# A change to a kernel

A Trainium2 kernel in raw Bass. Each change is traced through the code before it is run; then its result is given, and at the end why.

## The inputs

From the reference program:

~~~python
kernel_name = 'mk_dlrm_tower_d1_rec_r8_1d3df1'
~~~

The reference program's inputs, by name, type and shape:

~~~text
dense_ctx: float32 [1024, 16]
ids: int32 [1024, 39]
tbl_0: float32 [125000, 16]
tbl_1: float32 [125000, 16]
tbl_2: float32 [1000, 16]
tbl_3: float32 [1250, 16]
tbl_4: float32 [12500, 16]
tbl_5: float32 [1250, 16]
tbl_6: float32 [12500, 16]
tbl_7: float32 [12500, 16]
tbl_8: float32 [125000, 16]
tbl_9: float32 [125000, 16]
tbl_10: float32 [1000, 16]
tbl_11: float32 [125000, 16]
tbl_12: float32 [125000, 16]
tbl_13: float32 [1000, 16]
tbl_14: float32 [1250, 16]
tbl_15: float32 [125000, 16]
tbl_16: float32 [1000, 16]
tbl_17: float32 [1250, 16]
tbl_18: float32 [12500, 16]
tbl_19: float32 [12500, 16]
tbl_20: float32 [12500, 16]
tbl_21: float32 [1250, 16]
tbl_22: float32 [1250, 16]
tbl_23: float32 [1250, 16]
tbl_24: float32 [1250, 16]
tbl_25: float32 [12500, 16]
tbl_26: float32 [12500, 16]
tbl_27: float32 [12500, 16]
tbl_28: float32 [12500, 16]
tbl_29: float32 [1250, 16]
tbl_30: float32 [1000, 16]
tbl_31: float32 [1250, 16]
tbl_32: float32 [12500, 16]
tbl_33: float32 [1250, 16]
tbl_34: float32 [12500, 16]
tbl_35: float32 [1250, 16]
tbl_36: float32 [12500, 16]
tbl_37: float32 [12500, 16]
tbl_38: float32 [1000, 16]
W_top1: float32 [400, 512]
b_top1: float32 [512]
W_top2: float32 [512, 256]
b_top2: float32 [256]
W_top3: float32 [256, 1]
L0_rec_f0: float32 [1521, 128]
L0_rec_f1: float32 [4992, 128]
L0_rec_f2: float32 [4992, 128]
~~~

## The kernel

This version passes the check below. Parts that the changes do not touch are left out, as marked.

~~~python
import numpy as np
import concourse.bass as bass
from concourse import mybir
from concourse.alu_op_type import AluOpType as ALU
from contextlib import ExitStack
FP32 = mybir.dt.float32
F32R = mybir.dt.float32r
INT32 = mybir.dt.int32
ACT = mybir.ActivationFunctionType
AX = mybir.AxisListType
P = 128
B, F, D, M, DENSE = 1024, 39, 16, 128, 16
H1, H2 = 512, 256
GROUPS = B // P
TILES = D
TQ = 4
QUADS = TILES // TQ
COLS = TQ * P
ROT = F // 2 + 1
RPC = 3
CHUNKS = -(-ROT // RPC)
FPB = 4
BANKS = -(-F // FPB)
RING = 4
SLOTS = TILES * BANKS
ACT_BANKS = ((1, 4, 6, 9), (1, 4, 6, 9))
BLK = 8
NBLK = P // BLK
NARR = 8
FX = F + 1
ALL_QUADS = GROUPS * QUADS
HALF = D // 2
XW = RPC * F + 1
def bank_features(u):
    return range(FPB * u, min(F, FPB * u + FPB))
def features_of(act, i, u=BANKS):
    return sum(len(bank_features(k)) for k in range(u) if (k in ACT_BANKS[i % 2]) == act)
def features_before(act, i, u=0):
    return sum(features_of(act, k) for k in range(i)) + (features_of(act, i, u) if u else 0)
NA, ND = features_before(True, TILES), features_before(False, TILES)
SUMS = max(features_of(True, i) for i in range(2)) + 2
def halvings(n):
    steps, left = [], []
    while n > 1:
        steps.append((0, n // 2, n // 2))
        if n % 2:
            left.append(n - 1)
        n //= 2
    while len(left) > 1:
        steps.append((0, left.pop(), 1))
    return steps if left else steps[:-1], (left or [1])[0]
def steps_before(i):
    return sum(len(halvings(features_of(True, k) + 2)[0]) for k in range(i))
QSLOTS = TQ * BANKS
T_AT, XT_AT = -16, -14
Z_AT = [-4 + 4 * c for c in range(CHUNKS)]
HI_AT = [at + 2 for at in Z_AT]
LO_AT = [at + 3 for at in Z_AT]
L0_AT = [at + 9 for at in Z_AT]
X1H_AT, X1L_AT, S0_AT = L0_AT[-1] + 1, L0_AT[-1] + 2, L0_AT[-1] + 4
DT_SLOT = 18
P2_SLOT = [27 + 4 * t for t in range(NBLK)]
S2_SLOT, S2_PER_SLOT = 114, 2
MLP1_SLOT, MLP2_SLOT, MLP3_SLOT = 140, 148, 154
S0_COPY_SLOT = 149
XP0_AT = [XT_AT - QSLOTS + 1 + k for k in range(QUADS - 1)]
XP_SLOT = [94 + 4 * q for q in range(QUADS)]
GATHER_LAST, GATHER_FROM = 8, 11
GATHER_TILES = GATHER_LAST + TILES - GATHER_FROM
def rows_of(c):
    return F * min(RPC, ROT - RPC * c)
def slabs_of(c):
    return min(RPC, ROT - RPC * c)
def build(nc, ids, dense, tables, w0, w1, w2, wt1, bt1, wt2, bt2, wt3, c_ident, c_sel, c_mask, y):
    ctx = ExitStack()
    with ctx:
        def sb(name, shape, dt=FP32):
            return ctx.enter_context(nc.sbuf_tensor(name, shape, dt))
        def pb(name, shape):
            return ctx.enter_context(nc.psum_tensor(name, shape, FP32))
        def sem(name):
            return ctx.enter_context(nc.semaphore(name))
        ident = sb("ident", [P, P])
# ... lines 84 to 93 left out
        ids_all = sb("ids_all", [P, GROUPS, F], INT32)
        xg = sb("xg", [P, F * D])
        xp = sb("xp", [P, 2, D, XW])
        xt = sb("xt", [2 * F, COLS])
        x_rot = sb("x_rot", [RPC * F, CHUNKS, COLS])
        z_hi = sb("z_hi", [RPC * F, 2, COLS], F32R)
        z_lo = sb("z_lo", [RPC * F, 2, COLS], F32R)
        x1_hi = sb("x1_hi", [M, 2, COLS], F32R)
        x1_lo = sb("x1_lo", [M, 2, COLS], F32R)
# ... lines 103 to 106 left out
        p2 = sb("p2", [M, FX, P])
        s0_acc = sb("s0_acc", [M, P])
        s0_quad = sb("s0_quad", [M, P])
        s0_in = sb("s0_in", [M, P])
        s2_in = sb("s2_in", [M, P])
        dense_sb = sb("dense_sb", [P, DENSE])
        dense_t = sb("dense_t", [P, P])
        h1 = sb("h1", [P, H1 // P, P])
        h2 = sb("h2", [P, H2 // P, P])
        y_sb = sb("y_sb", [1, P])
        w1_stage = p2[:, 0:F, :].rearrange("g f m -> g (f m)")
        z0 = parts[0:RPC * F].rearrange("p a s m -> p (a s m)")[:, 0:CHUNKS * COLS].rearrange("p (c n) -> p c n", n=COLS)
        va, vb, vs = x2[0:RPC * F, 0:CHUNKS, :], x2[0:RPC * F, CHUNKS:2 * CHUNKS, :], x2r[0:RPC * F, 0:CHUNKS, :]
        w0_twice = nc.dram_tensor("w0_twice", (2, F, 2 * F, M), FP32).ap()
        xt_rows = nc.dram_tensor("xt_rows", (2 * F, COLS), FP32).ap()
        x0_rows = nc.dram_tensor("x0_rows", (P, D, FX), FP32).ap()
        u_ps = [pb(f"u_ps{i}", [P, FPB * M]) for i in range(RING)]
        a_ps = pb("a_ps", [P, COLS])
        z_ps = pb("z_ps", [P, COLS])
        x1_ps = pb("x1_ps", [M, COLS])
        post_ps = pb("post_ps", [P, 512])
# ... lines 128 to 135 left out
        dense_in = sem("dense_in")
        gathered = sem("gathered")
        x0_rows_in = sem("x0_rows_in")
        blk_in = sem("blk_in")
        rot_in = [sem(f"rot_in{c}") for c in range(CHUNKS)]
        x2r_in0 = [sem("x2r_in0")]
        x2r_in1 = [sem(f"x2r_in1_{n}") for n in range(NARR)]
        y_out = sem("y_out")
        xt_rows_in = sem("xt_rows_in")
        zeroed = sem("zeroed")
        blk_zeroed = sem("blk_zeroed")
        v_prep = sem("v_prep")
# ... lines 148 to 150 left out
        w1_bank_ready = sem("w1_bank_ready")
        w1_lo_ready = sem("w1_lo_ready")
        xp_ready = sem("xp_ready")
        xt_ready = sem("xt_ready")
        xt_copied = sem("xt_copied")
        z_ready = sem("z_ready")
        z_hi_ready = sem("z_hi_ready")
        z_lo_ready = sem("z_lo_ready")
        l0_done = sem("l0_done")
        x1_hi_ready = sem("x1_hi_ready")
        x1_lo_ready = sem("x1_lo_ready")
        s0_reduced = sem("s0_reduced")
        s0_added = sem("s0_added")
        s0_in_ready = sem("s0_in_ready")
        u_ready = sem("u_ready")
# ... lines 166 to 168 left out
        x2_ready = sem("x2_ready")
        p2_ready = sem("p2_ready")
        p2_copied = sem("p2_copied")
        s2_ready = sem("s2_ready")
        s2_copied = sem("s2_copied")
        dt_ready = sem("dt_ready")
# ... lines 175 to 178 left out
        h2_copied = sem("h2_copied")
        y_ready = sem("y_ready")
        y_copied = sem("y_copied")
        block = ctx.enter_context(nc.Block())
        def reach(eng, s, value):
            if value > 0:
                eng.wait_ge(s, value)
        def due(j, s, at):
            if (s - at) % QSLOTS:
                return None
            m = (s - at) // QSLOTS + 1
            n = j * QUADS + m
            if m < 0 or n >= ALL_QUADS:
                return None
            return n, m % QUADS, j + m // QUADS
        def chunk_due(j, s, ats):
            for c, at in enumerate(ats):
                if due(j, s, at):
                    return (c, *due(j, s, at))
            return None
        def before_group0():
            return range(min(T_AT, Z_AT[0]) - QSLOTS, 0)
        def by_vector(j, i):
            return j == GROUPS - 1 and i == TILES - 1
        def add_up(eng, j, i):
            s = parts[:, i % 2]
            eng.wait_ge(act_part, j * NA + features_before(True, i + 1))
            eng.wait_ge(dve_part, j * ND + features_before(False, i + 1))
            steps, left = halvings(features_of(True, i) + 2)
            done = j * steps_before(TILES) + steps_before(i)
            for n, (to, of, count) in enumerate(steps):
                if n:
                    eng.wait_ge(add_step, done + n)
                eng.tensor_tensor(s[:, to:to + count], s[:, to:to + count], s[:, of:of + count],
                                  ALU.add).then_inc(add_step, 1)
            eng.wait_ge(add_step, done + len(steps))
            if i == 0:
                reach(eng, x2r_in0[0], j * NBLK * 16)
            if i == TILES // 2:
                for arrived in x2r_in1:
                    reach(eng, arrived, j * NBLK // NARR * 16)
            eng.tensor_tensor(x2[:, i, :], s[:, 0, :], s[:, left, :], ALU.add).then_inc(x2_ready, 1)
        @block.sync
        def _(sp):
# ... lines 223 to 243 left out
                sp.dma_start(wt3_sb[:], wt3.rearrange("(k p) n -> p (k n)", p=P)).then_inc(mlp_in, 16)
                sp.dma_start(bt1_sb[:], bt1.rearrange("(k p) -> p k", p=P)).then_inc(mlp_in, 16)
                sp.dma_start(bt2_sb[:], bt2.rearrange("(k p) -> p k", p=P)).then_inc(mlp_in, 16)
            def rotate(n):
                sp.wait_ge(xt_copied, n + 1)
                reach(sp, z_ready, CHUNKS * n)
                sp.dma_start(xt_rows, xt[:]).then_inc(xt_rows_in, 16)
                sp.wait_ge(xt_rows_in, 16 * (n + 1))
                for c in range(CHUNKS):
                    stretches = bass.AP(tensor=xt_rows.tensor, offset=xt_rows.offset + RPC * c * COLS,
                                        ap=[[COLS, slabs_of(c)], [COLS, F], [1, COLS]])
                    sp.dma_start(x_rot[0:rows_of(c), c, :], stretches).then_inc(rot_in[c], 16)
            def regroup(half, arrived):
                rows = BLK * HALF
                for t in range(NBLK):
                    sp.dma_start(x2r[half * rows:(half + 1) * rows, t, :],
                                 x2[BLK * t:BLK * (t + 1), half * HALF:(half + 1) * HALF, :]
                                 ).then_inc(arrived[t * len(arrived) // NBLK], 16)
            def blocks(g):
                sp.wait_ge(xp_ready, QUADS * (g + 1))
                reach(sp, blk_in, BLK * 2 * 16 * g)
                sp.dma_start(x0_rows, xp[:, g % 2, :, XW - FX:XW]).then_inc(x0_rows_in, 16)
                sp.wait_ge(x0_rows_in, 16 * (g + 1))
                reach(sp, p2_ready, NBLK * g)
                for half in range(2):
                    for b in range(BLK):
                        row = (half * BLK + b) * HALF
                        sp.dma_start(blk[row:row + HALF, :, FX * b:FX * (b + 1)],
                                     x0_rows.rearrange("(t b) d f -> b d t f", b=BLK)[b, half * HALF:(half + 1) * HALF]
                                     ).then_inc(blk_in, 16)
            def store_y(g):
                sp.wait_ge(y_copied, g + 1)
                sp.dma_start(y[bass.ts(g, P), :].rearrange("b n -> n b"), y_sb[:]).then_inc(y_out, 16)
            def last_half(g):
                sp.wait_ge(x2_ready, (g + 1) * TILES)
                reach(sp, p2_ready, NBLK * g)
                regroup(1, x2r_in1)
            rotate(0)
            rotate(1)
            sp.wait_ge(blk_zeroed, 1)
            for j in range(GROUPS):
                if j > 0:
                    last_half(j - 1)
                if j > 1:
                    store_y(j - 2)
                if QUADS * j + 2 < ALL_QUADS:
                    rotate(QUADS * j + 2)
                reach(sp, dt_ready, j)
                sp.dma_start(dense_sb[:], dense[bass.ts(j, P), :]).then_inc(dense_in, 16)
                rotate(QUADS * j + 3)
                sp.wait_ge(x2_ready, j * TILES + TILES // 2)
                reach(sp, p2_ready, NBLK * j)
                regroup(0, x2r_in0)
                blocks(j)
                for m in (4, 5):
                    if QUADS * j + m < ALL_QUADS:
                        rotate(QUADS * j + m)
            last_half(GROUPS - 1)
            store_y(GROUPS - 2)
            store_y(GROUPS - 1)
            sp.wait_ge(y_out, 16 * GROUPS)
        @block.gpsimd
        def _(pool):
            def gathers(g, first, last):
                if first == 0:
                    reach(pool, xp_ready, QUADS * g)
                for f in range(first, last):
                    pool.indirect_dma_start(xg[:, D * f:D * (f + 1)], None, tables[f],
                                            bass.IndirectOffsetOnAxis(ap=ids_all[:, g, f:f + 1], axis=0)).then_inc(gathered, 16)
            def spread(n):
                return min(F, -(-F * n // GATHER_TILES))
            pool.wait_ge(ids0_in, 16)
            gathers(0, 0, F)
            pool.wait_ge(ids_in, 16)
            gathers(1, 0, spread(TILES - GATHER_FROM))
            pool.wait_ge(v_prep, CHUNKS + 2)
            for j in range(GROUPS):
                for i in range(TILES):
                    if i < GATHER_LAST and j + 1 < GROUPS:
                        n = i + TILES - GATHER_FROM
                        gathers(j + 1, spread(n), spread(n + 1))
                    if i >= GATHER_FROM and j + 2 < GROUPS:
                        n = i - GATHER_FROM
                        gathers(j + 2, spread(n), spread(n + 1))
                    if not by_vector(j, i):
                        add_up(pool, j, i)
        @block.tensor
        def _(pe):
            def transpose_x0(n, q, g):
                pe.wait_ge(xp_ready, n + 1)
                reach(pe, z_ready, CHUNKS * n)
                for r in range(TQ):
                    last = pe.transpose(a_ps[0:RPC * F, r * P:(r + 1) * P],
                                        xp[:, g % 2, q * TQ + r, 0:RPC * F], ident[:])
                last.then_inc(xt_ready, 1)
            def layer0(n, q, c):
                if c == 0:
                    reach(pe, x1_hi_ready, n)
                    reach(pe, x1_lo_ready, n)
                    reach(pe, s0_reduced, n)
                rows, k = rows_of(c), (CHUNKS * q + c) % 2
                if n == 0:
                    pe.wait_ge(z_ready, c + 1)
                    pe.matmul(x1_ps[:], vs[0:rows, c, :], z0[0:rows, c, :],
                              start=(c == 0), stop=(c == CHUNKS - 1)).then_inc(l0_done, 1)
                    return
                pe.wait_ge(z_hi_ready, CHUNKS * (n - 1) + c + 1)
                pe.wait_ge(z_lo_ready, CHUNKS * (n - 1) + c + 1)
                terms = ((v_hi, z_hi), (v_lo, z_hi), (v_hi, z_lo))
                for i, (v, zz) in enumerate(terms):
                    last = pe.matmul(x1_ps[:], v[0:rows, c, :], zz[0:rows, k, :],
                                     start=(c == 0 and i == 0), stop=(c == CHUNKS - 1 and i == 2))
                last.then_inc(l0_done, 1)
            def layer1(j, i, u):
# ... lines 358 to 375 left out
                for k, (x1, w) in enumerate(terms):
                    last = pe.matmul(out, x1[:, q % 2, r * P:(r + 1) * P], w[:, cols], start=(k == 0), stop=(k == 2))
                last.then_inc(u_ready, 1)
            def post(g, s, banks=(post_ps,)):
                if s == DT_SLOT:
                    pe.wait_ge(dense_in, 16 * (g + 1))
                    pe.matmul(post_ps[0:DENSE, 384:512], dense_sb[:], ident[:], start=True, stop=True).then_inc(dt_ready, 1)
                if s in P2_SLOT:
                    t = P2_SLOT.index(s)
                    if t == 0:
                        pe.wait_ge(x2r_in0[0], NBLK * 16 * (g + 1))
                        pe.wait_ge(blk_in, BLK * 2 * 16 * (g + 1))
                        pe.wait_ge(dt_copied, g + 1)
# ... lines 389 to 392 left out
                    pe.matmul(banks[t % len(banks)][:, 0:BLK * FX], x2r[:, t, :], blk[:, t, :],
                              start=True, stop=True).then_inc(p2_ready, 1)
                first = (s - S2_SLOT) * S2_PER_SLOT
                if 0 <= first < F:
                    if first == 0:
                        pe.wait_ge(p2_copied, NBLK * (g + 1))
                    for f in range(first, min(F, first + S2_PER_SLOT)):
                        last = pe.matmul(post_ps[:, 0:P], w2_sb[:, f, :], p2[:, f, :], start=(f == 0), stop=(f == F - 1))
                    if f == F - 1:
                        last.then_inc(s2_ready, 1)
                if MLP1_SLOT <= s < MLP1_SLOT + H1 // P:
                    n = s - MLP1_SLOT
# ... lines 405 to 420 left out
                if s == MLP3_SLOT:
                    pe.wait_ge(h2_copied, (g + 1) * (H2 // P))
                    for k in range(H2 // P):
                        last = pe.matmul(post_ps[0:1, 0:P], wt3_sb[:, k:k + 1], h2[:, k, :],
                                         start=(k == 0), stop=(k == H2 // P - 1))
                    last.then_inc(y_ready, 1)
            def ahead(j, s):
                if due(j, s, T_AT):
                    transpose_x0(*due(j, s, T_AT))
                if chunk_due(j, s, L0_AT):
                    c, n, q, _ = chunk_due(j, s, L0_AT)
                    layer0(n, q, c)
            pe.wait_ge(ident_in, 16)
            pe.wait_ge(v_prep, CHUNKS + 2)
            for s in before_group0():
                ahead(0, s)
            pe.wait_ge(v_hi_ready, 1)
            pe.wait_ge(v_lo_ready, 1)
            pe.wait_ge(w1_hi_ready, BANKS)
            pe.wait_ge(w1_lo_ready, BANKS)
            pe.wait_ge(w2_in, 16)
            pe.wait_ge(mlp_in, 16 * 6)
# ... lines 443 to 453 left out
        @block.scalar
        def _(act):
            act.dma_start(w1_stage, w1.rearrange("(f g) m -> g f m", g=M)).then_inc(w1_in, 16)
            def permute_x0(g, q):
                act.wait_ge(gathered, 16 * F * (g + 1))
                reach(act, xt_ready, QUADS * (g - 1))
                reach(act, dve_part, ND * (g - 1))
                reach(act, act_part, NA * (g - 1))
                reach(act, x0_rows_in, 16 * (g - 1))
                act.activation(xp[:, g % 2, TQ * q:TQ * (q + 1), 0:RPC * F].rearrange("p d (r f) -> p d r f", f=F),
                               xg[:].rearrange("p (f d) -> p d f", d=D)[:, TQ * q:TQ * (q + 1), :].unsqueeze(2).broadcast_to([P, TQ, RPC, F]),
                               ACT.Copy).then_inc(xp_ready, 1)
            def ahead(j, s):
                if due(j, s, XT_AT):
                    n, q, _ = due(j, s, XT_AT)
                    act.wait_ge(xt_ready, n + 1)
                    reach(act, xt_rows_in, 16 * n)
                    act.activation(xt[:], a_ps[0:2 * F, :], ACT.Copy).then_inc(xt_copied, 1)
                if chunk_due(j, s, HI_AT) and chunk_due(j, s, HI_AT)[1] > 0:
                    c, n, q, _ = chunk_due(j, s, HI_AT)
                    rows, k = rows_of(c), (CHUNKS * q + c) % 2
                    act.wait_ge(z_ready, CHUNKS * n + c + 1)
                    reach(act, l0_done, CHUNKS * n + c - 1)
                    act.activation(z_hi[0:rows, k, :], z_ps[0:rows, :], ACT.Copy).then_inc(z_hi_ready, 1)
                if due(j, s, X1H_AT):
                    n, q, _ = due(j, s, X1H_AT)
                    act.wait_ge(l0_done, CHUNKS * (n + 1))
                    reach(act, u_ready, QSLOTS * (n - 1))
                    act.activation(x1_hi[:, q % 2, :], x1_ps[:], ACT.Copy).then_inc(x1_hi_ready, 1)
            def post(g, s, banks=(post_ps,)):
                if s == DT_SLOT + 1:
                    act.wait_ge(dt_ready, g + 1)
                    act.activation(dense_t[0:DENSE, :], post_ps[0:DENSE, 384:512], ACT.Copy).then_inc(dt_copied, 1)
                for t in range(NBLK):
                    if s == P2_SLOT[t] + 1:
                        act.wait_ge(p2_ready, NBLK * g + t + 1)
                        act.activation(p2[:, :, BLK * t:BLK * (t + 1)],
                                       banks[t % len(banks)][:, 0:BLK * FX].rearrange("p (b f) -> p f b", f=FX),
                                       ACT.Copy).then_inc(p2_copied, 1)
                if s == S2_SLOT + F // S2_PER_SLOT + 1:
                    act.wait_ge(s2_ready, g + 1)
                    act.activation(s2_in[:], post_ps[:, 0:P], ACT.Copy).then_inc(s2_copied, 1)
                if s == MLP1_SLOT + H1 // P:
                    act.wait_ge(h1_ready, g + 1)
                    for n in range(H1 // P):
                        act.activation(h1[:, n, :], post_ps[:, n * P:(n + 1) * P], ACT.Relu,
                                       bias=bt1_sb[:, n:n + 1]).then_inc(h1_copied, 1)
                if s == MLP2_SLOT + H2 // P:
                    act.wait_ge(h2_ready, g + 1)
                    for n in range(H2 // P):
                        act.activation(h2[:, n, :], post_ps[:, n * P:(n + 1) * P], ACT.Relu,
                                       bias=bt2_sb[:, n:n + 1]).then_inc(h2_copied, 1)
                if s == MLP3_SLOT + 1:
                    act.wait_ge(y_ready, g + 1)
                    reach(act, y_out, 16 * g)
                    act.activation(y_sb[:], post_ps[0:1, 0:P], ACT.Copy).then_inc(y_copied, 1)
# ... lines 510 to 517 left out
            for c in range(CHUNKS):
                last = act.activation(v_hi[0:rows_of(c), c, :], vs[0:rows_of(c), c, :], ACT.Copy)
            last.then_inc(v_hi_ready, 1)
            permute_x0(0, 0)
            for s in before_group0():
                ahead(0, s)
                if s in XP0_AT:
                    permute_x0(0, XP0_AT.index(s) + 1)
            act.wait_ge(w1_lo_ready, BANKS)
            act.wait_ge(mlp_in, 16 * 6)
            for j in range(GROUPS):
                act.wait_ge(xp_ready, QUADS * (j + 1))
                for s in range(SLOTS):
                    i, u = divmod(s, BANKS)
                    if u in ACT_BANKS[i % 2]:
# ... lines 533 to 535 left out
                        for k, f in enumerate(bank_features(u)):
                            act.activation(parts[:, i % 2, features_of(True, i, u) + k, :],
                                           u_ps[s % RING][:, k * M:(k + 1) * M], ACT.Copy,
                                           scale=xp[:, j % 2, i, f:f + 1]).then_inc(act_part, 1)
                    if s in XP_SLOT and j + 1 < GROUPS:
                        permute_x0(j + 1, XP_SLOT.index(s))
                    ahead(j, s)
                    if j > 0:
                        post(j - 1, s)
            for s in range(SLOTS):
                post(GROUPS - 1, s, (post_ps, *u_ps[0:3]))
        @block.vector
        def _(dve):
            def ahead(j, s):
                if chunk_due(j, s, LO_AT) and chunk_due(j, s, LO_AT)[1] > 0:
                    c, n, q, _ = chunk_due(j, s, LO_AT)
                    rows, k = rows_of(c), (CHUNKS * q + c) % 2
                    dve.wait_ge(z_hi_ready, CHUNKS * (n - 1) + c + 1)
                    reach(dve, l0_done, CHUNKS * n + c - 1)
                    dve.tensor_tensor(z_lo[0:rows, k, :], z_ps[0:rows, :], z_hi[0:rows, k, :].bitcast(FP32),
                                      ALU.subtract).then_inc(z_lo_ready, 1)
                if chunk_due(j, s, Z_AT):
                    c, n, q, _ = chunk_due(j, s, Z_AT)
                    rows = rows_of(c)
                    if c == 0:
                        dve.wait_ge(xt_copied, n + 1)
                    dve.wait_ge(rot_in[c], 16 * (n + 1))
                    reach(dve, z_lo_ready, CHUNKS * (n - 1) + c)
                    dve.tensor_tensor(z0[0:rows, c, :] if n == 0 else z_ps[0:rows, :], a_ps[0:rows, :], x_rot[0:rows, c, :],
                                      ALU.mult).then_inc(z_ready, 1)
                if due(j, s, X1L_AT):
                    n, q, _ = due(j, s, X1L_AT)
                    dve.wait_ge(x1_hi_ready, n + 1)
                    reach(dve, u_ready, QSLOTS * (n - 1))
                    dve.tensor_tensor(x1_lo[:, q % 2, :], x1_ps[:], x1_hi[:, q % 2, :].bitcast(FP32),
                                      ALU.subtract).then_inc(x1_lo_ready, 1)
                if due(j, s, S0_AT):
                    n, q, g = due(j, s, S0_AT)
                    reach(dve, s0_added, n)
                    if q == 0:
                        reach(dve, s0_in_ready, g)
                    dve.tensor_reduce(s0_acc[:] if q == 0 else s0_quad[:], x1_ps[:].rearrange("m (d b) -> m b d", b=P),
                                      AX.X, ALU.add).then_inc(s0_reduced, 1)
                    dve.wait_ge(s0_reduced, n + 1)
                    if q == 0:
                        dve.nop().then_inc(s0_added, 1)
                    else:
                        dve.tensor_tensor(s0_acc[:], s0_acc[:], s0_quad[:], ALU.add).then_inc(s0_added, 1)
            dve.memset(xp[:, :, :, XW - 1:XW], 1.0).then_inc(zeroed, 1)
            dve.memset(dense_t[:], 0.0).then_inc(zeroed, 1)
            dve.memset(wt1_sb[:, 3, :], 0.0).then_inc(zeroed, 1)
# ... lines 587 to 600 left out
            for c in range(CHUNKS):
                last = dve.tensor_tensor(v_lo[0:rows_of(c), c, :], vs[0:rows_of(c), c, :],
                                         v_hi[0:rows_of(c), c, :].bitcast(FP32), ALU.subtract)
            last.then_inc(v_lo_ready, 1)
            for s in before_group0():
                ahead(0, s)
            for j in range(GROUPS):
                dve.wait_ge(xp_ready, QUADS * (j + 1))
                for s in range(SLOTS):
                    i, u = divmod(s, BANKS)
                    if u not in ACT_BANKS[i % 2]:
# ... lines 612 to 639 left out
def kernel(**inputs):
# ... lines 641 to 644 left out
    def given(name, a):
        a = np.ascontiguousarray(a)
        arrays[name] = a
        return nc.dram_tensor(name, a.shape, mybir.dt.from_np(a.dtype), kind="ExternalInput").ap()
    ids = given("ids", inputs["ids"])
    dense = given("dense_ctx", inputs["dense_ctx"])
# ... lines 651 to 657 left out
    y = nc.dram_tensor("y", (B, 1), FP32, kind="ExternalOutput").ap()
# ... lines 659 to 662 left out
~~~

## The check

Each version is built for the chip and then run in the instruction-level simulator with its race detector on. The run must end, and the outputs must be finite and agree with the reference within bounds. A version can fail by a data race, a semaphore race, a deadlock, NaN or inf, wrong values, a read of memory that it has not written, or a refusal by the build. The simulator fills memory that was never written with NaN and refuses most reads of bytes that still belong to an earlier tile.

## Change 1, to the kernel above

~~~diff
--- before.py
+++ after.py
@@ -27,6 +27,7 @@
 BLK = 8
 NBLK = P // BLK
 NARR = 8
+XR_ACT, XR_DVE = (2, 4, 6), (0, 1, 3, 5)
 FX = F + 1
 ALL_QUADS = GROUPS * QUADS
 HALF = D // 2
@@ -52,20 +53,21 @@
 def steps_before(i):
     return sum(len(halvings(features_of(True, k) + 2)[0]) for k in range(i))
 QSLOTS = TQ * BANKS
-T_AT, XT_AT = -16, -14
+A_AT = -10
 Z_AT = [-4 + 4 * c for c in range(CHUNKS)]
-HI_AT = [at + 2 for at in Z_AT]
-LO_AT = [at + 3 for at in Z_AT]
-L0_AT = [at + 9 for at in Z_AT]
-X1H_AT, X1L_AT, S0_AT = L0_AT[-1] + 1, L0_AT[-1] + 2, L0_AT[-1] + 4
+Z1_AT = [5 + 3 * c for c in range(CHUNKS)]
+HI, LO, L0 = 2, 3, 9
+X1H_AT, X1L_AT, S0_AT = Z_AT[-1] + L0 + 1, Z_AT[-1] + L0 + 2, Z_AT[-1] + L0 + 4
 DT_SLOT = 18
 P2_SLOT = [27 + 4 * t for t in range(NBLK)]
 S2_SLOT, S2_PER_SLOT = 114, 2
 MLP1_SLOT, MLP2_SLOT, MLP3_SLOT = 140, 148, 154
 S0_COPY_SLOT = 149
-XP0_AT = [XT_AT - QSLOTS + 1 + k for k in range(QUADS - 1)]
-XP_SLOT = [94 + 4 * q for q in range(QUADS)]
-GATHER_LAST, GATHER_FROM = 8, 11
+XP_SLOT = [82 + 4 * q for q in range(QUADS)]
+XP_T_SLOT = (93, 99, 158, SLOTS + 2)
+XT_AFTER = 2
+LAST_HALF_SLOT, Y_SLOT, DENSE_SLOT, HALF_SLOT, BLOCKS_SLOT = 11, 15, 16, 96, 112
+GATHER_LAST, GATHER_FROM = 7, 10
 GATHER_TILES = GATHER_LAST + TILES - GATHER_FROM
 def rows_of(c):
     return F * min(RPC, ROT - RPC * c)
@@ -94,7 +96,7 @@
         ids_all = sb("ids_all", [P, GROUPS, F], INT32)
         xg = sb("xg", [P, F * D])
         xp = sb("xp", [P, 2, D, XW])
-        xt = sb("xt", [2 * F, COLS])
+        xt = sb("xt", [RPC * F, 2, COLS])
         x_rot = sb("x_rot", [RPC * F, CHUNKS, COLS])
         z_hi = sb("z_hi", [RPC * F, 2, COLS], F32R)
         z_lo = sb("z_lo", [RPC * F, 2, COLS], F32R)
@@ -111,14 +113,14 @@
         s2_in = sb("s2_in", [M, P])
         dense_sb = sb("dense_sb", [P, DENSE])
         dense_t = sb("dense_t", [P, P])
-        h1 = sb("h1", [P, H1 // P, P])
-        h2 = sb("h2", [P, H2 // P, P])
+        h1, h2 = p2[:, 0:H1 // P, :], p2[:, H1 // P:H1 // P + H2 // P, :]
         y_sb = sb("y_sb", [1, P])
         w1_stage = p2[:, 0:F, :].rearrange("g f m -> g (f m)")
         z0 = parts[0:RPC * F].rearrange("p a s m -> p (a s m)")[:, 0:CHUNKS * COLS].rearrange("p (c n) -> p c n", n=COLS)
+        xr = p2[:].rearrange("g f m -> g (f m)")[:, 0:CHUNKS * TQ * RPC * F].rearrange("g (c d p) -> g c d p", c=CHUNKS, d=TQ)
         va, vb, vs = x2[0:RPC * F, 0:CHUNKS, :], x2[0:RPC * F, CHUNKS:2 * CHUNKS, :], x2r[0:RPC * F, 0:CHUNKS, :]
         w0_twice = nc.dram_tensor("w0_twice", (2, F, 2 * F, M), FP32).ap()
-        xt_rows = nc.dram_tensor("xt_rows", (2 * F, COLS), FP32).ap()
+        xt_rows = nc.dram_tensor("xt_rows", (2 * QUADS, 2 * F, COLS), FP32).ap()
         x0_rows = nc.dram_tensor("x0_rows", (P, D, FX), FP32).ap()
         u_ps = [pb(f"u_ps{i}", [P, FPB * M]) for i in range(RING)]
         a_ps = pb("a_ps", [P, COLS])
@@ -151,6 +153,11 @@
         w1_bank_ready = sem("w1_bank_ready")
         w1_lo_ready = sem("w1_lo_ready")
         xp_ready = sem("xp_ready")
+        xp0_ready = sem("xp0_ready")
+        xr_act = sem("xr_act")
+        xr_dve = sem("xr_dve")
+        rot0_ready = sem("rot0_ready")
+        a_ready = sem("a_ready")
         xt_ready = sem("xt_ready")
         xt_copied = sem("xt_copied")
         z_ready = sem("z_ready")
@@ -179,27 +186,44 @@
         h2_copied = sem("h2_copied")
         y_ready = sem("y_ready")
         y_copied = sem("y_copied")
+        first_banks = (*u_ps, z_ps)
         block = ctx.enter_context(nc.Block())
         def reach(eng, s, value):
             if value > 0:
                 eng.wait_ge(s, value)
-        def due(j, s, at):
-            if (s - at) % QSLOTS:
-                return None
-            m = (s - at) // QSLOTS + 1
-            n = j * QUADS + m
-            if m < 0 or n >= ALL_QUADS:
-                return None
-            return n, m % QUADS, j + m // QUADS
-        def chunk_due(j, s, ats):
-            for c, at in enumerate(ats):
-                if due(j, s, at):
-                    return (c, *due(j, s, at))
+        def due(j, s, at, at1=None):
+            for m in range(QUADS + 2):
+                n = j * QUADS + m
+                slot = (m - 1) * QSLOTS + (at1 if n == 1 and at1 is not None else at)
+                if s == slot and 0 < n < ALL_QUADS:
+                    return n, m % QUADS, j + m // QUADS
             return None
-        def before_group0():
-            return range(min(T_AT, Z_AT[0]) - QSLOTS, 0)
+        def chunk_due(j, s, later):
+            for c in range(CHUNKS):
+                if due(j, s, Z_AT[c] + later, Z1_AT[c] + later):
+                    return (c, *due(j, s, Z_AT[c] + later, Z1_AT[c] + later))
+            return None
+        def next_x0(j, s, later):
+            for q, slot in enumerate(XP_T_SLOT):
+                g = j + 1 - (slot + later) // SLOTS
+                if s == (slot + later) % SLOTS and g < GROUPS and QUADS * g + q >= QUADS - 1:
+                    return QUADS * g + q
+            return None
+        def xp_is_ready(eng, g, quads=QUADS):
+            eng.wait_ge(xp_ready, 1 + QUADS * (g - 1) + quads if g else 1)
+            if g == 0 and quads > 1:
+                eng.wait_ge(xp0_ready, quads - 1)
         def by_vector(j, i):
             return j == GROUPS - 1 and i == TILES - 1
+        def permute_x0(copy, g, q):
+            return copy(xp[:, g % 2, TQ * q:TQ * (q + 1), 0:RPC * F].rearrange("p d (r f) -> p d r f", f=F),
+                        xg[:].rearrange("p (f d) -> p d f", d=D)[:, TQ * q:TQ * (q + 1), :].unsqueeze(2)
+                        .broadcast_to([P, TQ, RPC, F]))
+        def rotate_x0(copy, c):
+            first = xp[:, 0, 0:TQ, RPC * c:RPC * c + F]
+            stretches = bass.AP(tensor=first.tensor, offset=first.offset,
+                                ap=[first.ap[0], first.ap[1], [1, slabs_of(c)], first.ap[2]])
+            return copy(xr[:, c, :, 0:rows_of(c)].rearrange("p d (k f) -> p d k f", f=F), stretches)
         def add_up(eng, j, i):
             s = parts[:, i % 2]
             eng.wait_ge(act_part, j * NA + features_before(True, i + 1))
@@ -244,15 +268,18 @@
                 sp.dma_start(wt3_sb[:], wt3.rearrange("(k p) n -> p (k n)", p=P)).then_inc(mlp_in, 16)
                 sp.dma_start(bt1_sb[:], bt1.rearrange("(k p) -> p k", p=P)).then_inc(mlp_in, 16)
                 sp.dma_start(bt2_sb[:], bt2.rearrange("(k p) -> p k", p=P)).then_inc(mlp_in, 16)
-            def rotate(n):
+            def store_xt(n):
                 sp.wait_ge(xt_copied, n + 1)
-                reach(sp, z_ready, CHUNKS * n)
-                sp.dma_start(xt_rows, xt[:]).then_inc(xt_rows_in, 16)
-                sp.wait_ge(xt_rows_in, 16 * (n + 1))
-                for c in range(CHUNKS):
-                    stretches = bass.AP(tensor=xt_rows.tensor, offset=xt_rows.offset + RPC * c * COLS,
-                                        ap=[[COLS, slabs_of(c)], [COLS, F], [1, COLS]])
-                    sp.dma_start(x_rot[0:rows_of(c), c, :], stretches).then_inc(rot_in[c], 16)
+                reach(sp, z_ready, CHUNKS * (n - 2 * QUADS + 1))
+                sp.dma_start(xt_rows[n % (2 * QUADS)], xt[0:2 * F, n % 2, :]).then_inc(xt_rows_in, 16)
+            def rotate(n, c):
+                sp.wait_ge(xt_rows_in, 16 * n)
+                if n > 1:
+                    sp.wait_ge(z_ready, CHUNKS * (n - 1) + c + 1)
+                rows = xt_rows[n % (2 * QUADS)]
+                stretches = bass.AP(tensor=rows.tensor, offset=rows.offset + RPC * c * COLS,
+                                    ap=[[COLS, slabs_of(c)], [COLS, F], [1, COLS]])
+                sp.dma_start(x_rot[0:rows_of(c), c, :], stretches).then_inc(rot_in[c], 16)
             def regroup(half, arrived):
                 rows = BLK * HALF
                 for t in range(NBLK):
@@ -260,7 +287,7 @@
                                  x2[BLK * t:BLK * (t + 1), half * HALF:(half + 1) * HALF, :]
                                  ).then_inc(arrived[t * len(arrived) // NBLK], 16)
             def blocks(g):
-                sp.wait_ge(xp_ready, QUADS * (g + 1))
+                xp_is_ready(sp, g)
                 reach(sp, blk_in, BLK * 2 * 16 * g)
                 sp.dma_start(x0_rows, xp[:, g % 2, :, XW - FX:XW]).then_inc(x0_rows_in, 16)
                 sp.wait_ge(x0_rows_in, 16 * (g + 1))
@@ -278,26 +305,32 @@
                 sp.wait_ge(x2_ready, (g + 1) * TILES)
                 reach(sp, p2_ready, NBLK * g)
                 regroup(1, x2r_in1)
-            rotate(0)
-            rotate(1)
+            store_xt(1)
+            for c in range(CHUNKS):
+                rotate(1, c)
+            store_xt(2)
             sp.wait_ge(blk_zeroed, 1)
             for j in range(GROUPS):
-                if j > 0:
-                    last_half(j - 1)
-                if j > 1:
-                    store_y(j - 2)
-                if QUADS * j + 2 < ALL_QUADS:
-                    rotate(QUADS * j + 2)
-                reach(sp, dt_ready, j)
-                sp.dma_start(dense_sb[:], dense[bass.ts(j, P), :]).then_inc(dense_in, 16)
-                rotate(QUADS * j + 3)
-                sp.wait_ge(x2_ready, j * TILES + TILES // 2)
-                reach(sp, p2_ready, NBLK * j)
-                regroup(0, x2r_in0)
-                blocks(j)
-                for m in (4, 5):
-                    if QUADS * j + m < ALL_QUADS:
-                        rotate(QUADS * j + m)
+                for s in range(SLOTS):
+                    if s == LAST_HALF_SLOT and j > 0:
+                        last_half(j - 1)
+                    if s == Y_SLOT and j > 1:
+                        store_y(j - 2)
+                    if s == DENSE_SLOT:
+                        reach(sp, dt_ready, j)
+                        sp.dma_start(dense_sb[:], dense[bass.ts(j, P), :]).then_inc(dense_in, 16)
+                    if s == HALF_SLOT:
+                        sp.wait_ge(x2_ready, j * TILES + TILES // 2)
+                        reach(sp, p2_ready, NBLK * j)
+                        regroup(0, x2r_in0)
+                    if s == BLOCKS_SLOT:
+                        blocks(j)
+                    if next_x0(j, s, XT_AFTER):
+                        store_xt(next_x0(j, s, XT_AFTER))
+                    if chunk_due(j, s, 0):
+                        c, n, q, _ = chunk_due(j, s, 0)
+                        if n + 1 < ALL_QUADS:
+                            rotate(n + 1, c)
             last_half(GROUPS - 1)
             store_y(GROUPS - 2)
             store_y(GROUPS - 1)
@@ -305,8 +338,8 @@
         @block.gpsimd
         def _(pool):
             def gathers(g, first, last):
-                if first == 0:
-                    reach(pool, xp_ready, QUADS * g)
+                if first == 0 and g > 0:
+                    xp_is_ready(pool, g - 1)
                 for f in range(first, last):
                     pool.indirect_dma_start(xg[:, D * f:D * (f + 1)], None, tables[f],
                                             bass.IndirectOffsetOnAxis(ap=ids_all[:, g, f:f + 1], axis=0)).then_inc(gathered, 16)
@@ -314,6 +347,9 @@
                 return min(F, -(-F * n // GATHER_TILES))
             pool.wait_ge(ids0_in, 16)
             gathers(0, 0, F)
+            pool.wait_ge(gathered, 16 * F)
+            for q in range(1, QUADS):
+                permute_x0(pool.tensor_copy, 0, q).then_inc(xp0_ready, 1)
             pool.wait_ge(ids_in, 16)
             gathers(1, 0, spread(TILES - GATHER_FROM))
             pool.wait_ge(v_prep, CHUNKS + 2)
@@ -329,13 +365,30 @@
                         add_up(pool, j, i)
         @block.tensor
         def _(pe):
-            def transpose_x0(n, q, g):
-                pe.wait_ge(xp_ready, n + 1)
-                reach(pe, z_ready, CHUNKS * n)
+            def transpose_x0(n):
+                g, q = divmod(n, QUADS)
+                xp_is_ready(pe, g, q + 1)
+                if n > 1:
+                    pe.wait_ge(xt_copied, n)
+                if q == 0:
+                    reach(pe, p2_copied, NBLK * (g - 1))
+                if q > 1:
+                    reach(pe, y_copied, g - 1)
+                out = post_ps if n else a_ps
                 for r in range(TQ):
-                    last = pe.transpose(a_ps[0:RPC * F, r * P:(r + 1) * P],
-                                        xp[:, g % 2, q * TQ + r, 0:RPC * F], ident[:])
+                    last = pe.transpose(out[0:RPC * F, r * P:(r + 1) * P], xp[:, g % 2, q * TQ + r, 0:RPC * F], ident[:])
                 last.then_inc(xt_ready, 1)
+            def transpose_rotated(c):
+                if c in XR_ACT:
+                    pe.wait_ge(xr_act, XR_ACT.index(c) + 1)
+                else:
+                    pe.wait_ge(xr_dve, XR_DVE.index(c) + 1)
+                if c >= len(first_banks):
+                    pe.wait_ge(z_ready, c - len(first_banks) + 1)
+                rows = rows_of(c)
+                for r in range(TQ):
+                    last = pe.transpose(first_banks[c % len(first_banks)][0:rows, r * P:(r + 1) * P], xr[:, c, r, 0:rows], ident[:])
+                last.then_inc(rot0_ready, 1)
             def layer0(n, q, c):
                 if c == 0:
                     reach(pe, x1_hi_ready, n)
@@ -379,6 +432,7 @@
             def post(g, s, banks=(post_ps,)):
                 if s == DT_SLOT:
                     pe.wait_ge(dense_in, 16 * (g + 1))
+                    pe.wait_ge(xt_copied, QUADS * min(g + 2, GROUPS))
                     pe.matmul(post_ps[0:DENSE, 384:512], dense_sb[:], ident[:], start=True, stop=True).then_inc(dt_ready, 1)
                 if s in P2_SLOT:
                     t = P2_SLOT.index(s)
@@ -396,6 +450,7 @@
                 if 0 <= first < F:
                     if first == 0:
                         pe.wait_ge(p2_copied, NBLK * (g + 1))
+                        reach(pe, xt_copied, min(QUADS * (g + 2) + 2, ALL_QUADS))
                     for f in range(first, min(F, first + S2_PER_SLOT)):
                         last = pe.matmul(post_ps[:, 0:P], w2_sb[:, f, :], p2[:, f, :], start=(f == 0), stop=(f == F - 1))
                     if f == F - 1:
@@ -425,15 +480,23 @@
                                          start=(k == 0), stop=(k == H2 // P - 1))
                     last.then_inc(y_ready, 1)
             def ahead(j, s):
-                if due(j, s, T_AT):
-                    transpose_x0(*due(j, s, T_AT))
-                if chunk_due(j, s, L0_AT):
-                    c, n, q, _ = chunk_due(j, s, L0_AT)
+                if next_x0(j, s, 0):
+                    transpose_x0(next_x0(j, s, 0))
+                if chunk_due(j, s, L0):
+                    c, n, q, _ = chunk_due(j, s, L0)
                     layer0(n, q, c)
             pe.wait_ge(ident_in, 16)
             pe.wait_ge(v_prep, CHUNKS + 2)
-            for s in before_group0():
-                ahead(0, s)
+            pe.wait_ge(w1_lo_ready, BANKS)
+            transpose_x0(0)
+            for c in range(CHUNKS + 2):
+                if c < CHUNKS:
+                    transpose_rotated(c)
+                if c >= 2:
+                    layer0(0, 0, c - 2)
+                if c == 2:
+                    transpose_x0(1)
+            transpose_x0(2)
             pe.wait_ge(v_hi_ready, 1)
             pe.wait_ge(v_lo_ready, 1)
             pe.wait_ge(w1_hi_ready, BANKS)
@@ -454,32 +517,41 @@
         @block.scalar
         def _(act):
             act.dma_start(w1_stage, w1.rearrange("(f g) m -> g f m", g=M)).then_inc(w1_in, 16)
-            def permute_x0(g, q):
+            def permute(g, q):
                 act.wait_ge(gathered, 16 * F * (g + 1))
                 reach(act, xt_ready, QUADS * (g - 1))
                 reach(act, dve_part, ND * (g - 1))
                 reach(act, act_part, NA * (g - 1))
                 reach(act, x0_rows_in, 16 * (g - 1))
-                act.activation(xp[:, g % 2, TQ * q:TQ * (q + 1), 0:RPC * F].rearrange("p d (r f) -> p d r f", f=F),
-                               xg[:].rearrange("p (f d) -> p d f", d=D)[:, TQ * q:TQ * (q + 1), :].unsqueeze(2).broadcast_to([P, TQ, RPC, F]),
-                               ACT.Copy).then_inc(xp_ready, 1)
+                permute_x0(lambda out, x: act.activation(out, x, ACT.Copy), g, q).then_inc(xp_ready, 1)
+            def copy_xt(n):
+                act.wait_ge(xt_ready, n + 1)
+                reach(act, a_ready, n - 2)
+                if n == 2:
+                    act.wait_ge(z_ready, CHUNKS)
+                reach(act, xt_rows_in, 16 * (n - 2))
+                act.activation(xt[:, n % 2, :], (post_ps if n else a_ps)[0:RPC * F, :], ACT.Copy).then_inc(xt_copied, 1)
+            def stand_by(n):
+                act.wait_ge(xt_copied, n + 1)
+                act.wait_ge(z_ready, CHUNKS * n)
+                act.activation(a_ps[0:RPC * F, :], xt[:, n % 2, :], ACT.Copy).then_inc(a_ready, 1)
+            def x1_high(n):
+                act.wait_ge(l0_done, CHUNKS * (n + 1))
+                reach(act, u_ready, QSLOTS * (n - 1))
+                act.activation(x1_hi[:, n % 2, :], x1_ps[:], ACT.Copy).then_inc(x1_hi_ready, 1)
             def ahead(j, s):
-                if due(j, s, XT_AT):
-                    n, q, _ = due(j, s, XT_AT)
-                    act.wait_ge(xt_ready, n + 1)
-                    reach(act, xt_rows_in, 16 * n)
-                    act.activation(xt[:], a_ps[0:2 * F, :], ACT.Copy).then_inc(xt_copied, 1)
-                if chunk_due(j, s, HI_AT) and chunk_due(j, s, HI_AT)[1] > 0:
-                    c, n, q, _ = chunk_due(j, s, HI_AT)
+                if next_x0(j, s, XT_AFTER):
+                    copy_xt(next_x0(j, s, XT_AFTER))
+                if due(j, s, A_AT, 0) and due(j, s, A_AT, 0)[0] > 1:
+                    stand_by(due(j, s, A_AT, 0)[0])
+                if chunk_due(j, s, HI):
+                    c, n, q, _ = chunk_due(j, s, HI)
                     rows, k = rows_of(c), (CHUNKS * q + c) % 2
                     act.wait_ge(z_ready, CHUNKS * n + c + 1)
                     reach(act, l0_done, CHUNKS * n + c - 1)
                     act.activation(z_hi[0:rows, k, :], z_ps[0:rows, :], ACT.Copy).then_inc(z_hi_ready, 1)
                 if due(j, s, X1H_AT):
-                    n, q, _ = due(j, s, X1H_AT)
-                    act.wait_ge(l0_done, CHUNKS * (n + 1))
-                    reach(act, u_ready, QSLOTS * (n - 1))
-                    act.activation(x1_hi[:, q % 2, :], x1_ps[:], ACT.Copy).then_inc(x1_hi_ready, 1)
+                    x1_high(due(j, s, X1H_AT)[0])
             def post(g, s, banks=(post_ps,)):
                 if s == DT_SLOT + 1:
                     act.wait_ge(dt_ready, g + 1)
@@ -518,15 +590,21 @@
             for c in range(CHUNKS):
                 last = act.activation(v_hi[0:rows_of(c), c, :], vs[0:rows_of(c), c, :], ACT.Copy)
             last.then_inc(v_hi_ready, 1)
-            permute_x0(0, 0)
-            for s in before_group0():
-                ahead(0, s)
-                if s in XP0_AT:
-                    permute_x0(0, XP0_AT.index(s) + 1)
+            permute(0, 0)
             act.wait_ge(w1_lo_ready, BANKS)
+            for c in XR_ACT[:2]:
+                rotate_x0(lambda out, x: act.activation(out, x, ACT.Copy), c).then_inc(xr_act, 1)
+                if c == XR_ACT[0]:
+                    copy_xt(0)
+            copy_xt(1)
+            for c in XR_ACT[2:]:
+                rotate_x0(lambda out, x: act.activation(out, x, ACT.Copy), c).then_inc(xr_act, 1)
+            stand_by(1)
+            x1_high(0)
+            copy_xt(2)
             act.wait_ge(mlp_in, 16 * 6)
             for j in range(GROUPS):
-                act.wait_ge(xp_ready, QUADS * (j + 1))
+                xp_is_ready(act, j)
                 for s in range(SLOTS):
                     i, u = divmod(s, BANKS)
                     if u in ACT_BANKS[i % 2]:
@@ -538,7 +616,7 @@
                                            u_ps[s % RING][:, k * M:(k + 1) * M], ACT.Copy,
                                            scale=xp[:, j % 2, i, f:f + 1]).then_inc(act_part, 1)
                     if s in XP_SLOT and j + 1 < GROUPS:
-                        permute_x0(j + 1, XP_SLOT.index(s))
+                        permute(j + 1, XP_SLOT.index(s))
                     ahead(j, s)
                     if j > 0:
                         post(j - 1, s)
@@ -547,40 +625,48 @@
         @block.vector
         def _(dve):
             def ahead(j, s):
-                if chunk_due(j, s, LO_AT) and chunk_due(j, s, LO_AT)[1] > 0:
-                    c, n, q, _ = chunk_due(j, s, LO_AT)
+                if chunk_due(j, s, LO):
+                    c, n, q, _ = chunk_due(j, s, LO)
                     rows, k = rows_of(c), (CHUNKS * q + c) % 2
                     dve.wait_ge(z_hi_ready, CHUNKS * (n - 1) + c + 1)
                     reach(dve, l0_done, CHUNKS * n + c - 1)
                     dve.tensor_tensor(z_lo[0:rows, k, :], z_ps[0:rows, :], z_hi[0:rows, k, :].bitcast(FP32),
                                       ALU.subtract).then_inc(z_lo_ready, 1)
-                if chunk_due(j, s, Z_AT):
-                    c, n, q, _ = chunk_due(j, s, Z_AT)
+                if chunk_due(j, s, 0):
+                    c, n, q, _ = chunk_due(j, s, 0)
                     rows = rows_of(c)
                     if c == 0:
-                        dve.wait_ge(xt_copied, n + 1)
-                    dve.wait_ge(rot_in[c], 16 * (n + 1))
+                        dve.wait_ge(a_ready, n)
+                    dve.wait_ge(rot_in[c], 16 * n)
                     reach(dve, z_lo_ready, CHUNKS * (n - 1) + c)
-                    dve.tensor_tensor(z0[0:rows, c, :] if n == 0 else z_ps[0:rows, :], a_ps[0:rows, :], x_rot[0:rows, c, :],
-                                      ALU.mult).then_inc(z_ready, 1)
+                    dve.tensor_tensor(z_ps[0:rows, :], a_ps[0:rows, :], x_rot[0:rows, c, :], ALU.mult).then_inc(z_ready, 1)
                 if due(j, s, X1L_AT):
-                    n, q, _ = due(j, s, X1L_AT)
-                    dve.wait_ge(x1_hi_ready, n + 1)
-                    reach(dve, u_ready, QSLOTS * (n - 1))
-                    dve.tensor_tensor(x1_lo[:, q % 2, :], x1_ps[:], x1_hi[:, q % 2, :].bitcast(FP32),
-                                      ALU.subtract).then_inc(x1_lo_ready, 1)
+                    x1_low(due(j, s, X1L_AT)[0])
                 if due(j, s, S0_AT):
-                    n, q, g = due(j, s, S0_AT)
-                    reach(dve, s0_added, n)
-                    if q == 0:
-                        reach(dve, s0_in_ready, g)
-                    dve.tensor_reduce(s0_acc[:] if q == 0 else s0_quad[:], x1_ps[:].rearrange("m (d b) -> m b d", b=P),
-                                      AX.X, ALU.add).then_inc(s0_reduced, 1)
-                    dve.wait_ge(s0_reduced, n + 1)
-                    if q == 0:
-                        dve.nop().then_inc(s0_added, 1)
-                    else:
-                        dve.tensor_tensor(s0_acc[:], s0_acc[:], s0_quad[:], ALU.add).then_inc(s0_added, 1)
+                    sum_x1(due(j, s, S0_AT)[0])
+            def x1_low(n):
+                dve.wait_ge(x1_hi_ready, n + 1)
+                reach(dve, u_ready, QSLOTS * (n - 1))
+                dve.tensor_tensor(x1_lo[:, n % 2, :], x1_ps[:], x1_hi[:, n % 2, :].bitcast(FP32),
+                                  ALU.subtract).then_inc(x1_lo_ready, 1)
+            def sum_x1(n):
+                g, q = divmod(n, QUADS)
+                reach(dve, s0_added, n)
+                if q == 0:
+                    reach(dve, s0_in_ready, g)
+                dve.tensor_reduce(s0_acc[:] if q == 0 else s0_quad[:], x1_ps[:].rearrange("m (d b) -> m b d", b=P),
+                                  AX.X, ALU.add).then_inc(s0_reduced, 1)
+                dve.wait_ge(s0_reduced, n + 1)
+                if q == 0:
+                    dve.nop().then_inc(s0_added, 1)
+                else:
+                    dve.tensor_tensor(s0_acc[:], s0_acc[:], s0_quad[:], ALU.add).then_inc(s0_added, 1)
+            def first_product(c):
+                rows = rows_of(c)
+                dve.wait_ge(xt_copied, 1)
+                dve.wait_ge(rot0_ready, c + 1)
+                dve.tensor_tensor(z0[0:rows, c, :], first_banks[c % len(first_banks)][0:rows, :], xt[0:rows, 0, :],
+                                  ALU.mult).then_inc(z_ready, 1)
             dve.memset(xp[:, :, :, XW - 1:XW], 1.0).then_inc(zeroed, 1)
             dve.memset(dense_t[:], 0.0).then_inc(zeroed, 1)
             dve.memset(wt1_sb[:, 3, :], 0.0).then_inc(zeroed, 1)
@@ -602,10 +688,18 @@
                 last = dve.tensor_tensor(v_lo[0:rows_of(c), c, :], vs[0:rows_of(c), c, :],
                                          v_hi[0:rows_of(c), c, :].bitcast(FP32), ALU.subtract)
             last.then_inc(v_lo_ready, 1)
-            for s in before_group0():
-                ahead(0, s)
+            dve.wait_ge(w1_lo_ready, BANKS)
+            dve.wait_ge(xp_ready, 1)
+            for c in XR_DVE[:2]:
+                rotate_x0(dve.tensor_copy, c).then_inc(xr_dve, 1)
+            for c in range(CHUNKS):
+                if c < len(XR_DVE) - 2:
+                    rotate_x0(dve.tensor_copy, XR_DVE[c + 2]).then_inc(xr_dve, 1)
+                first_product(c)
+            x1_low(0)
+            sum_x1(0)
             for j in range(GROUPS):
-                dve.wait_ge(xp_ready, QUADS * (j + 1))
+                xp_is_ready(dve, j)
                 for s in range(SLOTS):
                     i, u = divmod(s, BANKS)
                     if u not in ACT_BANKS[i % 2]:
~~~

### Trace

**Step 1. The diff, hunk by hunk.**
- Constants: `XR_ACT`, `XR_DVE`, `A_AT`, `Z1_AT`, `HI, LO, L0`, `XP_SLOT`, `XP_T_SLOT`, `XT_AFTER`, the SP slot names and the gather limits.
- Buffers: `xt` becomes [117, 2, 512]. `h1`, `h2` and `xr` become views of `p2`. `xt_rows` gets 8 slices.
- Semaphores: `xp0_ready`, `xr_act`, `xr_dve`, `rot0_ready`, `a_ready`. Banks: `first_banks` = `u_ps` 0 to 3 and `z_ps`.
- Helpers: `due`, `chunk_due`, `next_x0`, `xp_is_ready`, `permute_x0`, `rotate_x0`.
- SP: `rotate` is split into `store_xt(n)` and `rotate(n, c)`. The body becomes a loop over 160 slots.
- Pool: waits through `xp_is_ready`, three permuting copies, new gather spread.
- PE: `transpose_x0(n)` into `post_ps`, `transpose_rotated`, two waits in `post`, a new prologue.
- ACT: `permute`, `copy_xt`, `stand_by`, `x1_high`, a new prologue.
- DVE: `x1_low`, `sum_x1`, `first_product`, a new prologue.

**Step 2. Numbers.** BANKS = 10, QSLOTS = 40, SLOTS = 160, CHUNKS = 7, QUADS = 4, ALL_QUADS = 32. `Z_AT` = -4, 0, 4, ..., 20. `Z1_AT` = 5, 8, ..., 23. `due` gives slot = (m-1)*40 + at, with n = 4j + m. For group 0, chunk 0 falls at slot 5 for n=1, 36 for n=2, 76 for n=3, 116 for n=4 and 156 for n=5.

**Step 3. Does `xr` fit, and who writes it?** It needs 7*4*117 = 3276 of the 5120 floats of `p2`. ACT and DVE both wait `w1_lo_ready` for BANKS before writing over `w1_stage`. The largest column read is in chunk 5, 15+2+38 = 55, below 117. All of it lies in quad 0, which `permute(0, 0)` wrote. Each transpose waits `xr_act` or `xr_dve`, so the access is closed.

**Step 4. Does the prologue run?** PE transposes n=0, then rotated 0, 1, 2, and waits `z_ready` 1 for layer 0. DVE needs `xt_copied` 1, which ACT gives after chunk 2. `transpose_x0(1)` comes at c == 2, so ACT passes `copy_xt(1)` and reaches chunk 6. PE waits for `xr_act` 3 only at c=6. Chunks 5 and 6 reuse `u_ps[0]` and `u_ps[1]` after `z_ready` 1 and 2. Then come `stand_by(1)` (`z_ready` 7), `x1_high(0)` (`l0_done` 7), and `copy_xt(2)` (`xt_ready` 3, `z_ready` 7). Nothing blocks.

**Step 5. Pool and `xp_ready`.** Group 0 gives `xp_ready` 1 and `xp0_ready` 3. Later groups give four each, which matches 1 + 4(g-1) + quads. The GpSimd copies are SBUF to SBUF and wait `gathered` for 16*39 first. The gather spread has 13 parts: six early (i = 10 to 15, or before the loop) and seven at i = 0 to 6. All 39 are issued, and `xg` is overwritten only after `xp_is_ready`.

**Step 6. The slots of n=1.** `X1H_AT` = 30, but the last layer 0 chunk of n=1 is at 23+9 = 32. Does ACT at slot 30 hang on PE at slot 32? ACT has finished its hi part at 25 and DVE its lo part at 26. The four-bank ring asks PE at slot 32 only for slots already emptied, subject to `layer1`, whose waits are left out. No cycle shows here.

**Step 7. `xt` and `a_ready`.** `copy_xt(n)` waits `a_ready` n-2 and `xt_rows_in` 16(n-2). Stand-bys are at 30 (n=2), 70 (n=3), 110 (n=4), 150 (n=5). Copies are at slot 4 (n=3), 95 (n=4), 101 (n=5). Each precedes its stand-by and follows the stand-by of n-2. The two halves are held safely.

**Step 8. `xt_rows_in` shared by two stores.** SP issues `store_xt(2)` before the loop and `store_xt(3)` at slot 4. Does anything order the end of store 2 before store 3? `copy_xt(3)` waits only for 16, which is store 1, and SP waits only on `blk_zeroed` between them. At slot 5 `rotate(2, 0)` waits for 32. The Trainium skill (DMA: Bandwidth & Descriptors) warns that two in-flight DMAs on one semaphore can meet such a wait before the first has landed. This is a possible semaphore race that depends on timing.

**Step 9. SP's slot loop, followed by count.** `xt_rows_in` gains 16 per store, and `rotate(n, c)` begins with `sp.wait_ge(xt_rows_in, 16 * n)`.
- Before the loop: stores 1 and 2, so 32 in the end.
- s=0: `next_x0(0, 0, 2)` finds q=2, g=0, n=2, refused by `>= QUADS - 1`.
- s=4: q=3, g=0, n=3, store 3, so 48.
- s=5 to 23: `rotate(2, c)` needs 32.
- s=36 to 60: `rotate(3, c)` needs 48, which is met.
- s=76: `chunk_due(0, 76, 0)` gives c=0, n=3, because (3-1)*40-4 = 76. SP calls `rotate(4, 0)` and waits for 64.

Where is store 4 issued? `next_x0(j, s, XT_AFTER)` returns n=4 at j=0 only for s = 93+2 = 95. It is issued by SP itself, 19 slots further down the same queue. The count stands at 48.

**Step 10. Can another engine raise it?** Only `store_xt` increments `xt_rows_in`, and it runs only on SP. Was an earlier copy of quad 4 possible? `permute(1, 0)` is at ACT slot 82 and the PE transpose at 93, but neither stores. So SP waits at slot 76 for its own later instruction.

**Step 11. The rest of the machine.** DVE's products of n=3 have their `rot_in` counts of 48. At slot 116, n=4 needs `rot_in[0]` 64, which never arrives, so DVE stops. SP never reaches `regroup` at 96 either. The same shape recurs at slot 156, where `rotate(6, 0)` needs store 6, due at slot 0 of the next group.

**Step 12. Other places, briefly.** `h1` and `h2` in `p2` are written after `s2_ready` by the MLP order, with the `h1_ready` lines left out. The `post_ps` sharing waits on `xt_copied`, `p2_copied` and `y_copied`. For `DT_SLOT` of group g in loop j=g+1, the count 4(g+2) is reached at ACT slot 4, before 18. No further cycle is seen.

**Step 13. Weighing.** The wait at SP slot 76 cannot be met on any schedule, since its only source stands behind it in one in-order stream. The shared count of step 8 comes earlier in time but is only possible. The forecast is a deadlock, with a semaphore race as the lesser alternative.

Verdict before the run: it deadlocks (chance of passing: 4 in 100).

### Result

The version failed with a data race.

~~~text
RaceCondition: Single-core race (core 0)
READ(xp) without proper synchronization with prior op WRITE(xp) which is Activation instruction #29, but this READ is only synchronized with Activation instructions through #21.
Prior Instruction I-11308 : ACT Activation wait:S[gathered]>=624 out=[dt.float32@xp_set:[[3776, 128], [118, 4], [1, 117]]] in=[dt.float32@xg_set:[[624, 128], [1, 4], [0, 3], [16, 39]], 0, 1, 0] func=ActivationFunctionType.Copy  update:S[xp_ready]++1
Current Instruction I-11310 : ACT Activation wait:S[w1_lo_ready]>=10 out=[dt.float32@p2_set+936:[[5120, 128], [1, 468]]] in=[dt.float32@xp_set+6:[[3776, 128], [118, 4], [1, 3], [1, 39]], 0, 1, 0] func=ActivationFunctionType.Copy  update:S[xr_act]++1
~~~

## Trying a fix

The read is ACT's first `rotate_x0`, chunk 2 (`p2_set+936`, `xp_set+6`). The write is `permute(0, 0)`, ACT instruction #29, which raises `xp_ready`. ACT is synchronized with its own work only through #21: the added prologue waits for `w1_lo_ready`, not `xp_ready`. Program order does not publish the write; DVE already waits `xp_ready` 1. ACT needs the same wait before its rotations.

Two faults behind it need mending. Steps 9 and 10 hold: `rotate(4, 0)` at SP slot 76 wants 64 before store 4 at slot 95; `rotate(6, 0)` at 156 precedes store 6. Rotations 20 slots later follow their stores and still precede the products, 40 slots on. Step 8 holds too: store 3 is not ordered after store 2, so `store_xt` must await its predecessors.

~~~diff
--- before.py
+++ after.py
@@ -66,5 +66,5 @@
 XP_SLOT = [82 + 4 * q for q in range(QUADS)]
 XP_T_SLOT = (93, 99, 158, SLOTS + 2)
-XT_AFTER = 2
+XT_AFTER, ROT_AFTER = 2, 20
 LAST_HALF_SLOT, Y_SLOT, DENSE_SLOT, HALF_SLOT, BLOCKS_SLOT = 11, 15, 16, 96, 112
 GATHER_LAST, GATHER_FROM = 7, 10
@@ -272,4 +272,5 @@
                 sp.wait_ge(xt_copied, n + 1)
                 reach(sp, z_ready, CHUNKS * (n - 2 * QUADS + 1))
+                reach(sp, xt_rows_in, 16 * (n - 1))
                 sp.dma_start(xt_rows[n % (2 * QUADS)], xt[0:2 * F, n % 2, :]).then_inc(xt_rows_in, 16)
             def rotate(n, c):
@@ -328,6 +329,6 @@
                     if next_x0(j, s, XT_AFTER):
                         store_xt(next_x0(j, s, XT_AFTER))
-                    if chunk_due(j, s, 0):
-                        c, n, q, _ = chunk_due(j, s, 0)
+                    if chunk_due(j, s, ROT_AFTER):
+                        c, n, q, _ = chunk_due(j, s, ROT_AFTER)
                         if n + 1 < ALL_QUADS:
                             rotate(n + 1, c)
@@ -593,4 +594,5 @@
             permute(0, 0)
             act.wait_ge(w1_lo_ready, BANKS)
+            act.wait_ge(xp_ready, 1)
             for c in XR_ACT[:2]:
                 rotate_x0(lambda out, x: act.activation(out, x, ACT.Copy), c).then_inc(xr_act, 1)
~~~

`xp_ready` 1 comes from the earlier `permute(0, 0)`, so ACT's wait ends and orders the read. Rotations now fall at slot 96 for n=4 and at slot 16 of the next group for n=6, behind stores at 95 and 0. The wait for 16(n-1) counts only earlier stores, so it cannot block itself. The risk is another race in the new prologue or in left-out lines, and SP waiting at 11 or 96 ahead of a rotation. Chance of passing: 66 in 100.

The patched version passed the check.

The run confirms that the patched version passes the check, though it was not run on a chip. The patch cures the race. The deadlock and shared-count hunks were not tested alone. Rotations give up 20 slots of lead. For n=2 the products come 31 to 37 slots after the earlier products, not "40 slots on", still behind the rotations. The `store_xt` wait newly orders only q=3; the other stores already follow such a wait.

## Why change 1 failed

The rule, read from the message, is that a read after a write on one engine needs a wait or an explicit drain that orders it after the end of the write, such as a wait on the semaphore that the write raises, or on one raised by work that is itself ordered after that end. In the earlier kernel `act.wait_ge(xp_ready, QUADS * (j + 1))` preceded ACT's reads of `xp`.

Harm on a chip is unclear. The Trainium skill (VectorE: DVE Perf Modes) measured stale same-engine reads on DVE and of a ScalarE accumulator output used as the next `scale`; neither is a streamed ScalarE operand.

The trace in hindsight. Step 3 failed. It said of the reads that "All of it lies in quad 0, which `permute(0, 0)` wrote" and closed on PE's waits for `xr_act` and `xr_dve`. Those guard `xr`; nobody asked what orders ACT's read of `xp` after its own write. The printed code pointed the other way: `stand_by` waits on `xt_copied`, which ACT itself raises, before it reads the `xt` that ACT wrote.

Step 3 also miscounted the last column: chunk 6 reaches 18+1+38 = 57, not 55, still below 117. Step 4 checked only for blocking.

The deadlock of steps 9 to 11 follows from the code, but no run showed it, since the race lies in the prologue. In the patched version `rotate(4, 0)` comes at slot 96, after store 4 at 95. The semaphore race of step 8 was no matter of timing alone: store 3 was ordered neither after the wait for 32 nor after store 2, whose increment that wait counts. The added wait in `store_xt` supplies the second order. Step 13 ranked only the faults it had.

To carry over. When a change adds a prologue read of a buffer that the same engine has just written, find, before the read, the wait or explicit drain that orders it after that write's end, such as a wait on the write's own semaphore or a chain of waits that starts from it. A wait on an unrelated semaphore, or program order alone, does not satisfy the checker.
